# A change to a kernel

A Trainium2 kernel in raw Bass. Each change is traced through the code before it is run; then its result is given, and at the end why.

## The inputs

The reference program's inputs, by name, type and shape:

~~~text
L0_attn_a_hidden_states: float32 [8, 256, 256]
L0_attn_a_wq: float32 [256, 256]
L0_attn_a_wk: float32 [256, 256]
L0_attn_a_wv: float32 [256, 256]
L0_attn_a_wo: float32 [256, 256]
L0_attn_a_bern_u: float32 [1, 16]
L0_attn_b_wq: float32 [256, 3072]
L0_attn_b_wkv_a: float32 [256, 128]
L0_attn_b_wkv_b: float32 [64, 4096]
L0_attn_b_wo: float32 [2048, 256]
L0_attn_b_kv_norm_scale: float32 [64]
L0_ffn_W_gate: float32 [16, 256]
L0_ffn_W_qkv: float32 [768, 256]
~~~

## The kernel

This version passes the check below. Parts that the changes do not touch are left out, as marked.

~~~python
from contextlib import ExitStack
import concourse.bass as bass
from concourse import mybir
B, T, D, H = 8, 256, 256, 16
P = 128
NT = T // P
NC = D // P
HD = D // H
NOPE, ROPE, VD, LORA = 128, 64, 128, 64
QH = NOPE + ROPE
SB, RB = T // 10, T // 2
E_TOK = T - RB
# ... lines 13 to 21 left out
BIG = 1.0e4
# ... lines 23 to 27 left out
C_DESC = C_HM + NC * H
# ... lines 29 to 37 left out
W_PE = W_ABS + H * LORA
W_COLS = W_PE + H * ROPE
PV_SLOT, BACK_SLOT, DIVIDE_SLOT = 5, 6, 7
# ... lines 41 to 46 stand in the diff
    return 1 if h == H - 1 else h % 3
def before(h):
    for back in range(h - 1, h - H - 1, -1):
        if slot_of(back % H) == slot_of(h):
            return back + 1
def hybrid_layers_kernel(nc, x_in, a_wT, a_woT, a_u, f_wT, b_wqn, b_wqp, b_wkT, b_wvT, b_wo, b_wkva,
# ... lines 53 to 59 left out
    with ctx:
# ... lines 61 to 64 left out
        x_all = sb("x_all", [P, B * NT * D])
# ... lines 66 to 77 left out
        rope1 = sb("rope1", [P, NC, T])
        x_hi = sb("x_hi", [P, NC, TX], f32r)
        x_lo = sb("x_lo", [P, NC, TX], f32r)
        f_hi = sb("f_hi", [P, NC, F_COLS], f32r)
        f_lo = sb("f_lo", [P, NC, F_COLS], f32r)
        q_hi = sb("q_hi", [P, NC, T], f32r)
        q_lo = sb("q_lo", [P, NC, T], f32r)
# ... lines 85 to 99 left out
        arena = sb("arena", [P, ARENA])
        ident = cst[:, C_ID:C_ID + P]
        ps = [ctx.enter_context(nc.psum_tensor(f"bank{i}", [P, 512], f32)) for i in range(8)]
        ps_s, ps_t, ps_o, ps_a, ps_b = ps[0:3], ps[3:5], ps[5], ps[6], ps[7]
# ... lines 104 to 126 left out
        sa = signals("attn_a", "a", **HEADS16, hT=3, q_ps=1, qr_ps=1, q_rot1=1, q_rot2=1, q_f=1, k_ps=1, kr_ps=1,
                     k_rot1=1, k_rot2=1, k_f=1, k_hi=1, k_lo=1, q_last=2, e_ps=1, e_dve=11, e_exp=3, v_ps=1,
                     v_big=1, v_small=1, small_in=H // G, rep=2, yT_ps=NC, yT=NC, wo_ps=NT, guarded=8)
        sf = [signals("ffn", "f", **HEADS16, q_ps=1, gate_ps=1, k_ps=1, v_ps=1, gate=10, gate_exp=1, k_sel=2,
                      k48=3, kT_ps=1, k_stack=1, v_sel=2)]
        sf.append({**sf[0], "past": B})
        sm = signals("attn_b", "b", kva_ps=1, kva=3, rms=2, k_tok=2, kT_ps=1, kT=1, qa_ps=4, qa_out=4, qr_ps=4,
                     qr_dve=4, qr_out=4, qT_ps=8, qT_act=4, qT_dve=4, normed=2 * H, wo_ps=H // 2)
# ... lines 135 to 137 left out
        def wait_apart(eng, signal, value):
            value = value if isinstance(value, int) else eng.to_reg(value)
            eng.wait_ge(s_const, 48)
            eng.wait_ge(signal, value)
        def late_group(b, h, slot, first, work):
            g, rest = divmod(h - slot, G)
            if rest == 0:
                if g >= 0:
                    work(b, g)
                elif not first:
# ... lines 148 to 159 left out
        def halves(p):
            return p[:, :].rearrange("p (t d) -> p t d", t=2)
        scope_a, scope_b = ExitStack(), ExitStack()
        a_hi = sb("a_hi", [P, NC, A_COLS], f32r, scope_a)
        a_lo = sb("a_lo", [P, NC, A_COLS], f32r, scope_a)
        wo_a = sb("wo_a", [P, NC, D], f32, scope_a)
        ka_stack = [sb(f"ka_stack{i}", [STK, H, KA_PAD], f32r, scope_a) for i in range(2)]
        k_hi = sb("k_hi", [P, NC, KA_PAD], f32r, scope_a)
        k_lo = sb("k_lo", [P, NC, KA_PAD], f32r, scope_a)
        rep_hi = sb("rep_hi", [P, NC, P], f32r, scope_a)
        rep_lo = sb("rep_lo", [P, NC, P], f32r, scope_a)
        scope_a.close()
        wb_hi = sb("wb_hi", [P, NC, W_COLS], f32r, scope_b)
        wb_lo = sb("wb_lo", [P, NC, W_COLS], f32r, scope_b)
# ... lines 174 to 193 left out
        st_a, st_f = cut((NC, A_COLS), (NC, F_COLS))
        (pg, s_guard, rot1, rot2, krot1, krot2, q_f, k_f, v_big0, v_big1, v_blk0, v_blk1, psmT, e_row, e_s, q_bd,
         b_row, yT, guard_t, guard_z, inf_m, psm, hT) = cut(
            (2, NT, G, 160), (2, NT, 160), (NC, T), (NC, T), (NC, KA_PAD), (NC, KA_PAD), (NC, T), (NC, KA_PAD),
            (H, VC), (H, VC), (G, G, VC), (G, G, VC), (2, T), (KA,), (16,), (NC, H), (D,), (NC, T), (NT * D,),
            (NT * D,), (NT * D,), (2, NT, P), (NC, TX))
        v_big, v_blk = [v_big0, v_big1], [v_blk0, v_blk1]
        lg, g_s, g_d, g_e, g_eq, g_hot, g_hotv, g_pick, kv_sh = cut(
            (NT, H), (NT, 4), (NT, H), (NT, H), (NT, H), (NT, H), (NT, H), (NT, D), (NT, HD))
        st_wqn, st_wo, st_wk, st_wv, st_pe = cut((H, D), (H, D), (H, LORA), (H, LORA), (NC, W_ABS + H * ROPE))
# ... lines 204 to 209 stand in the diff
        def mm3(out_ap, lhs, rhs, stop=True):
            (lh, ll), (rh, rl) = lhs, rhs
            steps = [(l, r, c) for c in range(NC) for l, r in ((lh, rh), (lh, rl), (ll, rh))]
            for i, (l, r, c) in enumerate(steps):
                last = nc.tensor.matmul(out_ap, l(c), r(c), start=i == 0, stop=stop and i == len(steps) - 1)
# ... lines 215 to 226 stand in the diff
                v.bn_stats(stats[:, t, :], x_tile(b, t)).then_inc(s["stats"], 1)
            wait_apart(v, *at(s, "stats", b, 2))
            for t in range(NT):
                v.bn_aggr(mv[:, t, :], stats[:, t, :]).then_inc(s["stats"], 1)
        def pool_rstd(s, b):
            g = nc.gpsimd
            wait_apart(g, *at(s, "stats", b, 4))
            g.tensor_scalar(var_eps[:, :], mv[:, :, 1], EPS_LN, None, ALU.add).then_inc(s["rstd"], 1)
            g.wait_ge(*at(s, "rstd", b, 1))
            g.tensor_tensor(rstd[:, :], var_eps[:, :], expo[:, :], ALU.pow).then_inc(s["rstd"], 1)
# ... lines 237 to 244 left out
        def pe_transpose_x(s, b):
            nc.tensor.wait_ge(*at(s, "xn", b, 1))
            for c in range(NC):
                for t in range(NT):
                    last = nc.tensor.transpose(halves(ps_a)[:, c, t * P:(t + 1) * P], xn[:, t, c * P:(c + 1) * P],
                                               ident)
            last.then_inc(s["xT"], 1)
        def act_x_hi(s, b):
            nc.scalar.wait_ge(*at(s, "xT", b, 1))
            nc.scalar.activation(x_hi[:, :, 0:T], halves(ps_a), ACT.Copy).then_inc(s["x_hi"], 1)
        def dve_x_lo(s, b):
            nc.vector.wait_ge(*at(s, "x_hi", b, 1))
            nc.vector.tensor_tensor(x_lo[:, :, 0:T], halves(ps_a), x_hi[:, :, 0:T].bitcast(f32),
# ... lines 258 to 266 left out
        def copy_probs(eng, s, b, h, n, group, more=None):
            act = on_act(s, h)
            eng.wait_ge(*at(s, "pT_ps", b, h + 1))
            if more:
                more(ps_t[h % 2][:, T:2 * T])
            eng.wait_ge(*at(s, "o_ps", b, h // group + 1 - 8 // group))
# ... lines 273 to 306 left out
        def _(sp):
# ... lines 308 to 316 left out
            for b in range(1, B):
# ... lines 318 to 333 left out
            def move_a(b, par):
                put(b, (k_hi, k_lo), scr_k, ("k_hi", "k_lo"), sa, k_put, k_got, 3)
                sp.wait_ge(*at(sa, "scores", b, -H))
                for row, hl in enumerate((0, 1, 0)):
                    sp.dma_start(ka_stack[par][row * HD:(row + 1) * HD, :, :].bitcast(f32),
                                 scr_k[hl].rearrange("(h d) t -> d h t", d=HD)).then_inc(k_got, 16)
# ... lines 340 to 346 stand in the diff
                    put(b, (q_hi, q_lo), scr_q, ("q_hi", "q_lo"), s, q_put[i + 1], q_got[i + 1], 3)
                    get_q(b, par, s, i + 1)
                def store(b):
# ... lines 350 to 357 stand in the diff
                run_batches(sp, lambda: move(0, 0), batch)
                if i == 1:
                    store(B - 1)
            ffn(0)
            sp.wait_ge(*at(sf[0], "x_done", B - 1, 1))
# ... lines 363 to 368 left out
            sp.wait_ge(*at(sm, "x_done", B - 1, 1))
            ffn(1)
            sp.wait_ge(s_out, 16 * B)
        @blk.gpsimd
        def _(pool):
# ... lines 374 to 386 left out
            def residual(s, b, src, ready):
                pool.wait_ge(*ready)
                g.tensor_tensor(x_batch(b), x_batch(b), src, ALU.add).then_inc(s["x_done"], 1)
            y_flat = y[:, :, :].rearrange("p t d -> p (t d)")
            def sums_a(b, q):
                r1, r2, f, hi, lo = (rot1, rot2, q_f, q_hi, q_lo) if q else (krot1, krot2, k_f, k_hi, k_lo)
                n = "q" if q else "k"
                pool.wait_ge(*at(sa, n + "_rot1", b, 1))
                pool.wait_ge(*at(sa, n + "_rot2", b, 1))
                pool.wait_ge(*at(sa, n + "_hi", b, 0))
                if q:
                    pool.wait_ge(*at(sa, "q_last", b, 0))
                else:
                    pool.wait_ge(*at(sa, "e_ps", b, 0))
                g.tensor_tensor(f, r1, r2, ALU.add).then_inc(sa["q_f"] if q else sa["k_f"], 1)
                pool.wait_ge(*at(sa, n + "_hi", b, 1))
# ... lines 403 to 434 stand in the diff
                pool_rstd(sm, b)
                wait_apart(pool, *at(sm, "kva", b, 3))
                g.tensor_scalar(rms[:, :], sq_sum[:, :], 1.0 / LORA, EPS_RMS, ALU.mult, ALU.add).then_inc(sm["rms"], 1)
                pool.wait_ge(*at(sm, "rms", b, 1))
                g.tensor_tensor(rms[:, :], rms[:, :], expo[:, :], ALU.pow).then_inc(sm["rms"], 1)
                for i in range(4):
                    t, hh = i // 2, i % 2
                    pool.wait_ge(*at(sm, "qr_dve", b, i + 1))
                    pool.wait_ge(*at(sm, "qT_ps", b, 0))
                    g.tensor_tensor(q_tok[:, t, hh * 8:(hh + 1) * 8, LORA:P],
                                    rope1[:, :, :].rearrange("p c (e d) -> p (c e) d", d=ROPE),
# ... lines 446 to 452 stand in the diff
        def _(act):
            a = nc.scalar
# ... lines 455 to 460 left out
            def exps(s, b, h):
# ... lines 462 to 469 left out
                else:
                    act.wait_ge(*at(s, "pT_ps", b, h - 3))
                    bank = ps_s[slot_of(h)] if s["kind"] == "f" else ps_s[h % 2]
                    for t, (lo, n) in enumerate(((0, P), (2 * P if s["kind"] == "f" else P, 2 * P))):
                        kw = dict(accum_out=sums[:, h % 4, t:t + 1]) if s["kind"] == "b" else {}
# ... lines 475 to 489 stand in the diff
                                   (lambda half: act_yT(b - 1, YT_SLOTS.index(h), half)) if late else None)
                    if s["kind"] == "b":
                        if h % 2 == 0 and h > 0:
                            act_ctx(b, h // 2 - 1)
                    else:
                        late_group(b, h, PV_SLOT, first, lambda bb, g: act_oT(s, bb, g))
# ... lines 496 to 499 left out
            def first_a(b, par, h):
                if h == 2:
                    act.wait_ge(*at(sa, "hT", b, 3))
                    act.wait_ge(*at(sa, "x_lo", b, 0))
                    a.activation(x_hi[:, :, :], hT, ACT.Copy).then_inc(sa["x_hi"], 1)
                elif h == 6:
                    act.wait_ge(*at(sa, "v_ps", b, 0))
                    a.activation(rep_hi[:, :, :].rearrange("p c (g k) -> p c g k", g=G),
                                 hT[:, :, 0:VC].unsqueeze(2).to_broadcast([P, NC, G, VC]),
                                 ACT.Copy).then_inc(sa["rep"], 1)
                elif h in (7, 9):
                    n, f, hi, puts = ("k", k_f, k_hi, k_put) if h == 7 else ("q", q_f, q_hi, q_put[0])
                    act.wait_ge(*at(sa, n + "_f", b, 1))
                    act.wait_ge(*at(sa, n + "_lo", b, 0))
                    act.wait_ge(puts, b * 32)
                    a.activation(hi[:, :, :], f, ACT.Copy).then_inc(sa[n + "_hi"], 1)
                elif h == 11:
                    act.wait_ge(*at(sa, "e_dve", b, 1))
                    for i, (lo, hi) in enumerate(((0, 1), (1, RB), (RB, KA))):
                        a.activation(e_row[0:H, lo:hi], e_row[0:H, lo:hi], ACT.Exp, scale=-1.0,
                                     bias=e_s[0:H, 2:3], accum_out=e_s[0:H, 3 + i:4 + i]).then_inc(sa["e_exp"], 1)
                elif h == 15:
                    act.wait_ge(*at(sa, "v_ps", b, 1))
# ... lines 523 to 534 stand in the diff
                act_yT(B - 1, c, ps_t[c][:, T:2 * T])
            act.wait_ge(*at(sa, "x_done", B - 1, 1))
            def ffn(s, i):
                def step(b, par, h):
                    if h == 3:
                        act_x_hi(s, b)
                    elif h == 6:
                        act.wait_ge(*at(s, "q_ps", b, 1))
                        act.wait_ge(q_put[i + 1], b * 32)
                        a.activation(q_hi[:, :, :], halves(ps_b), ACT.Copy).then_inc(s["q_hi"], 1)
                    elif h == 7:
                        act.wait_ge(*at(s, "gate", b, 3))
                        a.activation(g_e, g_d, ACT.Exp).then_inc(s["gate_exp"], 1)
                    elif h == 11:
# ... lines 549 to 555 stand in the diff
            act.wait_ge(s_stage, 16 * 6)
            a.activation(wb_hi[:, :, 0:W_ABS], st_pe[:, :, 0:W_ABS], ACT.Copy).then_inc(b_hi, 1)
            a.activation(wb_hi[:, :, W_PE:W_COLS], st_pe[:, :, W_ABS:], ACT.Copy).then_inc(b_hi, 1)
# ... lines 559 to 562 left out
            def act_ctx(b, p):
                act.wait_ge(*at(sm, "o_ps", b, p + 1))
                act.wait_ge(*at(sm, "wo_ps", b, p - 1))
                a.activation(oT[:, p % 2, :], halves(ps_o)[:, p % 2, :], ACT.Copy).then_inc(sm["oT"], 1)
            def step_b(b, par, h):
                if h == 2:
                    act_x_hi(sm, b)
                for i in Q_SLOTS.get(h, ()):
                    if i % 2 == 0:
# ... lines 572 to 574 left out
                        a.activation(q_tok[:, t, hh * 8:(hh + 1) * 8, 0:LORA],
                                     ps_a[:, :].rearrange("p (h d) -> p h d", h=8), ACT.Copy).then_inc(sm["qa_out"], 1)
                if h == 9:
                    act.wait_ge(*at(sm, "kT_ps", b, 1))
                    a.activation(kbT[par][:, :], ps_a[:, 0:T], ACT.Copy, scale=SCALE_B).then_inc(sm["kT"], 1)
                for i in QT_SLOTS.get(h, ()):
# ... lines 581 to 588 stand in the diff
            ffn(sf[1], 1)
        @blk.vector
        def _(dve):
            v = nc.vector
            def link(s, name, b, n, ins, fixed=False):
                ins.then_inc(s[name], 1)
                if fixed:
                    wait_apart(dve, *at(s, name, b, n))
                else:
                    dve.wait_ge(*at(s, name, b, n))
            for m in v_sh:
                v.memset(m[:, :, :], 0.0).then_inc(s_dfill, 1)
            v.memset(big_pos[:, :], BIG)
            v.memset(big_neg[:, :], -BIG)
# ... lines 603 to 624 left out
            def maxima(s, b, h):
                dve.wait_ge(*at(s, "scores", b, h + 1))
                for t in range(NT):
                    nm = neg_max[:, h % 4, t:t + 1]
                    if s["kind"] == "a":
                        if t == 0:
                            dve.wait_ge(*at(s, "exp", b, h - 1))
                        last = v.tensor_scalar(s_guard[:, h % 2, t, 0:KA], halves(ps_s[slot_of(h)])[:, t, 0:KA],
# ... lines 633 to 638 left out
            def normalize_probs(b, h):
                dve.wait_ge(*at(sm, "exp", b, h + 1))
                link(sm, "normed", b, 2 * h + 1, v.reciprocal(inv_sum[:, h % 4, :], sums[:, h % 4, :]))
                for t, (lo, n) in enumerate(((0, P), (P, 2 * P))):
# ... lines 643 to 659 stand in the diff
                        dve.wait_ge(*at(s, "pT_ps", b, (g - 1) * G))
                        v.tensor_copy(psm[:, g % 2, :, :].rearrange("p t (j k) -> p t j k", j=G)[:, :, :, 0:SB],
                                      pg[:, g % 2, :, :, RB:KA]).then_inc(s["small_in"], 1)
                    if not on_act(s, h):
                        more = None
                        if s["kind"] == "a" and h % G == G - 1:
                            more = lambda half: copy_small(b, h // G, half)
                        elif s["kind"] == "a" and h in WO_SLOTS and not first:
                            more = lambda half: guard_nan(b - 1, WO_SLOTS.index(h), half)
                        copy_probs(dve, s, b, h, n, G, more)
                    if s["kind"] == "a" and h in GUARD_SLOTS and not first:
                        guard_inf(b - 1, GUARD_SLOTS.index(h))
                    if s["kind"] != "b":
                        late_group(b, h, DIVIDE_SLOT, first, lambda bb, g: divide(s, bb, g))
# ... lines 674 to 676 left out
            def guard_nan(b, t, half):
# ... lines 678 to 680 left out
                link(sa, "guarded", b, 2 * t + 1, v.tensor_scalar(guard_t[:, part], half, 0.0, None, ALU.max))
                v.scalar_tensor_tensor(guard_z[:, part], half, 0.0, guard_t[:, part],
                                       op0=ALU.min, op1=ALU.add).then_inc(sa["guarded"], 1)
# ... lines 684 to 692 left out
            def divide(s, b, g):
                if g == 0 and s["kind"] == "a":
                    dve.wait_ge(*at(s, "yT_ps", b, 0))
                elif g == 0:
# ... lines 697 to 704 stand in the diff
                if h == 0:
                    dve_stats(sa, b)
                    dve_normalize(sa, b)
# ... lines 708 to 717 stand in the diff
                    second = h % 2 == 0
                    r, bank = ((krot1, krot2) if h < 7 else (rot1, rot2))[second], (ps_a, ps_b)[second]
# ... lines 720 to 722 left out
                    v.tensor_tensor(r, halves(bank)[:, :, 0:n_t],
                                    cst[:, table:table + n_t].unsqueeze(1).to_broadcast([P, NC, n_t]),
                                    ALU.mult).then_inc(sa[n + ("_rot1", "_rot2")[second]], 1)
                elif h == 9:
                    dve.wait_ge(*at(sa, "q_f", b, 1))
                    dve.wait_ge(*at(sa, "e_ps", b, 0))
                    for c in range(NC):
# ... lines 730 to 733 left out
                    v.tensor_copy(rep_lo[:, :, :].rearrange("p c (g k) -> p c g k", g=G),
                                  x_lo[:, :, 0:VC].bitcast(f32).unsqueeze(2).to_broadcast([P, NC, G, VC])
# ... lines 736 to 740 left out
                elif h in (12, 13):
                    e = [e_s[0:H, i:i + 1] for i in range(16)]
                    step_n = lambda n, ins: link(sa, "e_dve", b, n, ins)
                    if h == 12:
                        dve.wait_ge(*at(sa, "e_exp", b, 3))
                        step_n(2, v.scalar_tensor_tensor(e[6], e[3], e[4], e[5], op0=ALU.add, op1=ALU.add))
# ... lines 747 to 749 left out
                        v.tensor_scalar(e[10], e[9], 1.0 / (T - E_TOK - 1), 1e-6, ALU.mult, ALU.add)\
# ... lines 751 to 759 left out
                elif h == 15:
                    dve.wait_ge(*at(sa, "v_big", b, 1))
                    for j in range(G):
                        rows = slice(j * VC, (j + 1) * VC)
# ... lines 764 to 771 stand in the diff
            for t in range(NT):
                guard_nan(B - 1, t, ps_t[t][:, T:2 * T])
            for i in range(4):
                guard_inf(B - 1, i)
            dve.wait_ge(*at(sa, "x_done", B - 1, 1))
            def ffn(s, i):
                def step(b, par, h):
                    gate = lambda n, ins: link(s, "gate", b, n, ins)
# ... lines 780 to 785 left out
                    elif h == 5:
                        dve.wait_ge(*at(s, "gate_ps", b, 1))
                        gate(1, v.tensor_copy(lg, ps_a[:, 0:NT * H].rearrange("p (t h) -> p t h", t=NT)))
# ... lines 789 to 792 left out
                    elif h == 6:
# ... lines 794 to 799 left out
                        v.tensor_tensor(q_lo[:, :, :], halves(ps_b), q_hi[:, :, :].bitcast(f32),
                                        ALU.subtract).then_inc(s["q_lo"], 1)
                    elif h == 7:
# ... lines 803 to 805 left out
                        v.tensor_tensor(g_pick.rearrange("p t (h d) -> p t h d", h=H),
                                        halves(ps_a).rearrange("p t (h d) -> p t h d", h=H),
                                        g_hot.unsqueeze(3).to_broadcast([P, NT, H, HD]), ALU.mult).then_inc(s["k_sel"], 1)
                    elif h == 8:
                        dve.wait_ge(*at(s, "k_sel", b, 1))
                        v.tensor_reduce(kv_sh, g_pick.rearrange("p t (h d) -> p t d h", h=H), AX.X,
                                        ALU.add).then_inc(s["k_sel"], 1)
                    elif h == 9:
# ... lines 814 to 816 left out
                        link(s, "k48", b, 1, v.tensor_scalar(k48[:, :, 0:HD], kv_sh, scale, None, ALU.mult))
# ... lines 818 to 821 left out
                        v.tensor_reduce(g_s[:, :, 2], g_e, AX.X, ALU.add).then_inc(s["gate"], 1)
# ... lines 823 to 827 left out
                    elif h == 12:
                        dve.wait_ge(*at(s, "gate", b, 10))
                        dve.wait_ge(*at(s, "v_ps", b, 1))
                        v.tensor_tensor(g_pick.rearrange("p t (h d) -> p t h d", h=H),
                                        halves(ps_a).rearrange("p t (h d) -> p t h d", h=H),
                                        g_hotv.unsqueeze(3).to_broadcast([P, NT, H, HD]), ALU.mult)\
                            .then_inc(s["v_sel"], 1)
                    elif h == 13:
                        dve.wait_ge(*at(s, "v_sel", b, 1))
# ... lines 837 to 843 stand in the diff
            dve.wait_ge(s_stage, 16 * 6)
            dve.wait_ge(b_hi, 2)
# ... lines 846 to 854 left out
            for i in range(4):
                dve.wait_ge(b_prep, i + 5)
                v.tensor_copy(m_vo[:, 2 * i:2 * i + 2, :], halves(ps[4 + i])).then_inc(b_mvo, 1)
# ... lines 858 to 868 left out
            def step_b(b, par, h):
# ... lines 870 to 875 left out
                elif h == 3:
                    dve.wait_ge(*at(sm, "kva_ps", b, 1))
                    link(sm, "kva", b, 1, v.tensor_copy(kva_tok[:, :, :], halves(ps_b)[:, :, 0:W_ABS]))
                    for t in range(NT):
                        lat = kva_tok[:, t, 0:LORA]
                        v.tensor_tensor_reduce(out=k_rot[:, 0, t, :], in0=lat, in1=lat, scale=1.0, scalar=0.0,
                                               op0=ALU.mult, op1=ALU.add,
                                               accum_out=sq_sum[:, t:t + 1]).then_inc(sm["kva"], 1)
                elif h == 5:
                    dve.wait_ge(*at(sm, "kva", b, 3))
                    link(sm, "k_tok", b, 1, rotary((k_rot[:, 0], k_rot[:, 1]), kva_tok[:, :, LORA:W_ABS],
                                                   cosb, sinb, NT))
                    v.tensor_tensor(kv_tok[par][:, :, LORA:W_ABS], k_rot[:, 0], k_rot[:, 1], ALU.add)
# ... lines 889 to 893 left out
                for i in Q_SLOTS.get(h, ()):
                    if i % 2 == 1:
                        dve.wait_ge(*at(sm, "qr_ps", b, i // 2 + 1))
                        dve.wait_ge(*at(sm, "qr_out", b, i // 2))
                        rotary([r[:, :, :].rearrange("p c (e d) -> p (c e) d", d=ROPE) for r in (rope1, rope2)],
                               ps_b[:, :].rearrange("p (h d) -> p h d", h=8), cosb[:, i // 4, :], sinb[:, i // 4, :],
                               8).then_inc(sm["qr_dve"], 1)
                for i in QT_SLOTS.get(h, ()):
# ... lines 902 to 909 stand in the diff
            dve.wait_ge(*at(sm, "x_done", B - 1, 1))
            ffn(sf[1], 1)
        @blk.tensor
        def _(pe):
# ... lines 914 to 921 left out
            def scores(s, b, par, h, i=0):
                if s["kind"] == "a":
# ... lines 924 to 927 left out
                    for t in range(NT):
                        last = mm(halves(ps_s[slot_of(h)])[:, t, 0:KA_PAD], q_stack[par][:, h, t * P:(t + 1) * P],
                                  ka_stack[par][:, h, :], start=True, stop=True)
                elif s["kind"] == "f":
# ... lines 932 to 935 left out
                    for t in range(NT):
                        o = halves(ps_s[slot_of(h)])[:, t, :]
                        mm(o, q_stack[par][:, h, t * P:(t + 1) * P], kf_stack[par][:, :], start=True, stop=True)
                        last = mask(o[:, t * P:(t + 1) * P])
                else:
# ... lines 941 to 945 left out
                    for t in range(NT):
                        o = ps_s[h % 2][:, t * P:t * P + (t + 1) * P]
# ... lines 948 to 962 stand in the diff
                        if h % G == G - 1:
                            more = lambda half: small_transposes(b, h // G, half)
                        elif h in YT_SLOTS and not first:
                            more = lambda half: transpose_y(b - 1, YT_SLOTS.index(h), half)
                        elif h in WO_SLOTS and not first:
                            more = lambda half: project_y(b - 1, WO_SLOTS.index(h), half)
                        pe_transpose_probs(s, b, h, [pg[:, h // G % 2, t, h % G, 0:P] for t in range(NT)], more)
                        late_group(b, h, PV_SLOT, first,
                                   lambda bb, g: outputs_a(bb, par if g * G + PV_SLOT < H else 1 - par, g))
                    elif s["kind"] == "f":
                        pe.wait_ge(*at(s, "exp", b, h + 1))
                        pe_transpose_probs(s, b, h, [probs[:, h % 4, k * P:(k + 1) * P] for k in range(3)])
                        late_group(b, h, PV_SLOT, first,
                                   lambda bb, g: outputs_f(s, bb, par if g * G + PV_SLOT < H else 1 - par, g))
                    else:
                        pe.wait_ge(*at(s, "normed", b, 2 * h + 2))
                        pe_transpose_probs(s, b, h, [probs[:, h % 4, k * P:(k + 1) * P] for k in range(3)])
                        if h % 2 == 0 and h:
                            attend_b(b, par, h // 2 - 1)
                        if h % 2 == 1 and h > 2:
                            project_b(b, (h - 3) // 2)
                    if s["kind"] != "b":
                        late_group(b, h, BACK_SLOT, first, lambda bb, g: pe_untranspose(s, bb, g))
# ... lines 986 to 994 left out
            def project_y(b, t, half):
                pe.wait_ge(*at(sa, "yT", b, NC))
                for c in range(NC):
                    last = mm(half, yT[:, c, t * P:(t + 1) * P], wo_a[:, c, :], start=c == 0, stop=c == NC - 1)
# ... lines 999 to 1012 left out
            def outputs_f(s, b, par, g):
# ... lines 1014 to 1017 left out
                for k, (lo, n) in enumerate(((0, T), (T, P))):
                    for j in range(G):
                        last = mm(ps_o[j * VC:(j + 1) * VC, T - n:T], v_sh[par][:, k, :],
                                  probsT[:, (g * G + j) % 8, lo:lo + n], start=k == 0, stop=k == 1,
# ... lines 1022 to 1029 stand in the diff
                if h == 1:
                    pe.wait_ge(*at(sa, "v_big", b, 0))
                    pe.wait_ge(*at(sa, "v_small", b, 0))
                    pe_transpose_x(sa, b)
                elif h in (4, 5, 6, 7):
# ... lines 1035 to 1041 left out
                    bank, w = (ps_a, ps_b)[h % 2], (2, 3, 0, 1)[h - 4]
                    lo, n_t = (T - RB, KA_PAD) if h < 6 else (0, T)
                    for c in range(NC):
                        last = mm3(halves(bank)[:, c, 0:n_t], cols(AW, w * D + c * P, P), cols(X, lo, n_t))
                    last.then_inc(sa[n], 1)
                elif h == 10:
                    pe.wait_ge(*at(sa, "k_f", b, 1))
                    pe.wait_ge(*at(sa, "q_last", b, 2))
                    for c in range(NC):
                        mm(ps_b[0:H, 0:KA_PAD], q_bd[:, c, :], k_f[:, c, :], start=c == 0, stop=c == NC - 1)
                    tok = tuple((lambda c, w=w: w[:, c, E_TOK:E_TOK + 1].to_broadcast([P, P])) for w in X)
                    mm3(ps_b[:, T:2 * T], tok, cols(AW, 4 * D, D)).then_inc(sa["e_ps"], 1)
                elif h == 14:
                    pe.wait_ge(*at(sa, "q_rot1", b, 1))
                    pe.wait_ge(*at(sa, "e_dve", b, 11))
                    pe.wait_ge(*at(sa, "rep", b, 2))
                    mm3(ps_a[:, 0:D], cols((rep_hi, rep_lo), 0, P), cols(AW, 4 * D, D))
# ... lines 1059 to 1066 stand in the diff
            for act in (True, False):
                pe.wait_ge(*copied(sa, B - 1, H - 1, act))
            for c in range(NC):
                transpose_y(B - 1, c, ps_t[c][:, T:2 * T])
            for t in range(NT):
                project_y(B - 1, t, ps_t[t][:, T:2 * T])
            pe.wait_ge(*at(sa, "x_done", B - 1, 1))
            def ffn(s, i):
                def step(b, par, h):
                    if h == 2:
                        pe.wait_ge(*at(s, "v_sel", b, 0))
                        pe_transpose_x(s, b)
                    elif h == 4:
                        pe.wait_ge(*at(s, "x_lo", b, 1))
                        for t in range(NT):
                            last = mm3(ps_a[:, t * H:(t + 1) * H], cols(X, t * P, P), cols(FW, F_G, H))
                        last.then_inc(s["gate_ps"], 1)
                        pe.wait_ge(*at(s, "k_stack", b, 0))
                        mm3(halves(ps_b)[:, 0, :], cols(FW, 0, P), cols(X, 0, T))
                    elif h == 5:
                        mm3(halves(ps_b)[:, 1, :], cols(FW, P, P), cols(X, 0, T)).then_inc(s["q_ps"], 1)
                    elif h == 6:
                        pe.wait_ge(*at(s, "gate", b, 1))
                        for t in range(NT):
                            last = mm3(halves(ps_a)[:, t, :], cols(X, t * P, P), cols(FW, F_K, D))
                        last.then_inc(s["k_ps"], 1)
                    elif h == 9:
                        pe.wait_ge(*at(s, "k_sel", b, 1))
                        for t in range(NT):
                            last = mm3(halves(ps_a)[:, t, :], cols(X, t * P, P), cols(FW, F_V, D))
                        last.then_inc(s["v_ps"], 1)
                    elif h == 10:
                        pe.wait_ge(*at(s, "q_lo", b, 1))
                        wait_apart(pe, *at(s, "k48", b, 3))
                        for t in range(NT):
# ... lines 1102 to 1108 stand in the diff
            ffn(sf[0], 0)
            pe.wait_ge(s_stage, 16 * 6)
            for i in range(4):
# ... lines 1112 to 1125 left out
            def attend_b(b, par, p):
                pe_wait_copies(sm, b, 2 * p, 2)
                pe.wait_ge(*at(sm, "oT", b, p))
                for k, (lo, n) in enumerate(((0, T), (T, P))):
                    for j in range(2):
                        last = mm(halves(ps_o)[j * LORA:(j + 1) * LORA, p % 2, T - n:T], kv_tok[par][:, k, 0:LORA],
# ... lines 1132 to 1134 left out
            def project_b(b, p):
# ... lines 1136 to 1138 left out
                for t in range(NT):
                    last = mm(halves(ps_s[2])[:, t, :], oT[:, p % 2, t * P:(t + 1) * P], m_vo[:, p, :],
                              start=p == 0 and t == 0, stop=p == H // 2 - 1, skip_group_check=True)
                last.then_inc(sm["wo_ps"], 1)
            def step_b(b, par, h):
# ... lines 1144 to 1146 left out
                elif h == 3:
                    pe.wait_ge(*at(sm, "x_lo", b, 1))
                    pe.wait_ge(*at(sm, "qT_act", b, 0))
                    for t in range(NT):
                        last = mm3(halves(ps_b)[:, t, 0:192], cols(X, t * P, P), cols(WB, 0, 192))
                    last.then_inc(sm["kva_ps"], 1)
                for i in Q_SLOTS.get(h, ()):
# ... lines 1154 to 1159 left out
                    mm3((ps_a, ps_b)[rot][:, :], cols(X, t * P, P), cols(WB, (W_ABS, W_PE)[rot] + hh * 512, 512))\
                        .then_inc((sm["qa_ps"], sm["qr_ps"])[rot], 1)
                if h == 9:
                    pe.wait_ge(*at(sm, "qa_out", b, 4))
                    pe.wait_ge(*at(sm, "k_tok", b, 2))
                    for t in range(NT):
                        last = transpose(ps_a[:, t * P:(t + 1) * P], kv_tok[par][:, t, :], ident)
                    last.then_inc(sm["kT_ps"], 1)
                for i in QT_SLOTS.get(h, ()):
# ... lines 1169 to 1175 left out
                    for j in range(2):
                        for t in range(NT):
# ... lines 1178 to 1185 stand in the diff
            pe.wait_ge(*at(sm, "x_done", B - 1, 1))
            ffn(sf[1], 1)
def constants():
# ... lines 1189 to 1203 left out
    for t in range(NC):
# ... lines 1205 to 1217 left out
def kernel(**inputs):
# ... lines 1219 to 1249 left out
    out = nc.dram_tensor("out", (B, T, D), mybir.dt.float32, kind="ExternalOutput").ap()
# ... lines 1251 to 1253 left out
~~~

## The check

Each version is built for the chip and then run in the instruction-level simulator with its race detector on. The run must end, and the outputs must be finite and agree with the reference within bounds. A version can fail by a data race, a semaphore race, a deadlock, NaN or inf, wrong values, a read of memory that it has not written, or a refusal by the build. The simulator fills memory that was never written with NaN and refuses most reads of bytes that still belong to an earlier tile.

## Change 1, to the kernel above

~~~diff
--- before.py
+++ after.py
@@ -41,6 +41,7 @@
 YT_SLOTS, WO_SLOTS, GUARD_SLOTS = (4, 5), (6, 8), (9, 10, 11, 12)
 Q_SLOTS = {4: (0, 1), 5: (2,), 6: (3, 4), 7: (5,), 8: (6, 7)}
 QT_SLOTS = {10: (0, 1), 11: (2,), 12: (3, 4), 13: (5,), 14: (6,), 15: (7,)}
+AHEAD = {"a": 8, "f": 6, "b": 0}
 def lead(kind):
     return 1 if kind == "b" else 2
 def slot_of(h):
@@ -204,6 +205,7 @@
         qT0, qT1, q_tok = cut((H, T), (H, T), (NT, H, P))
         qT = [qT0, qT1]
         rope2 = y
+        h_pos = rope1
         X, AW, FW, WB = (x_hi, x_lo), (a_hi, a_lo), (f_hi, f_lo), (wb_hi, wb_lo)
         def cols(pair, lo, n):
             return tuple((lambda c, w=w: w[:, c, lo:lo + n]) for w in pair)
@@ -215,12 +217,26 @@
             return last
         def run_batches(eng, first, body):
             first()
-            body(0, 0, True, False)
-            with eng.Fori(0, B // 2 - 1) as pair:
+            body(0, 0, True, 2)
+            with eng.Fori(0, B // 2 - 2) as pair:
                 b = pair * 2 + 1
-                body(b, 1, False, False)
-                body(b + 1, 0, False, False)
-            body(B - 1, 1, False, True)
+                body(b, 1, False, 2)
+                body(b + 1, 0, False, 2)
+            body(B - 3, 1, False, 2)
+            body(B - 2, 0, False, 1)
+            body(B - 1, 1, False, 0)
+        def prepare(kind, b, par, h, left, step):
+            slot = h + AHEAD[kind]
+            if slot < H:
+                if left >= 1:
+                    step(b + 1, 1 - par, slot)
+            elif left >= 2:
+                step(b + 2, par, slot - H)
+        def prepare_first(kind, step):
+            for slot in range(H):
+                step(0, 0, slot)
+            for slot in range(AHEAD[kind]):
+                step(1, 1, slot)
         def dve_stats(s, b):
             v = nc.vector
             for t in range(NT):
@@ -340,7 +356,7 @@
                 put(b, (q_hi, q_lo), scr_q, ("q_hi", "q_lo"), sa, q_put[0], q_got[0], 3)
                 get_q(b, par, sa, 0)
             run_batches(sp, lambda: move_a(0, 0),
-                        lambda b, par, first, last: None if last else move_a(b + 1, 1 - par))
+                        lambda b, par, first, left: move_a(b + 1, 1 - par) if left else None)
             def ffn(i):
                 s = sf[i]
                 def move(b, par):
@@ -350,8 +366,8 @@
                     sp.wait_ge(*at(s, "x_done", b, 1))
                     sp.dma_start(out[ds(b, 1)].rearrange("o (t p) d -> p (o t) d", p=P),
                                  x_batch(b).rearrange("p (t d) -> p t d", t=NT)).then_inc(s_out, 16)
-                def batch(b, par, first, last):
-                    if not last:
+                def batch(b, par, first, left):
+                    if left:
                         move(b + 1, 1 - par)
                     if i == 1 and not first:
                         store(b - 1)
@@ -403,32 +419,45 @@
                 pool.wait_ge(q_put[0] if q else k_put, b * 32)
                 g.tensor_tensor(lo[:, :, :], f, hi[:, :, :].bitcast(f32), ALU.subtract)\
                     .then_inc(sa["q_lo"] if q else sa["k_lo"], 1)
-            def first_a(b):
-                pool_rstd(sa, b)
+            def x_lo_a(b):
                 pool.wait_ge(*at(sa, "x_hi", b, 1))
                 g.tensor_tensor(x_lo[:, :, :], hT[:, :, :], x_hi[:, :, :].bitcast(f32), ALU.subtract)\
                     .then_inc(sa["x_lo"], 1)
-                sums_a(b, False)
-                sums_a(b, True)
             def residual_a(b):
                 residual(sa, b, guard_z, at(sa, "guarded", b, 8))
-            def batch_a(b, par, first, last):
-                if not last:
-                    first_a(b + 1)
+            def first_a():
+                pool_rstd(sa, 0)
+                x_lo_a(0)
+                sums_a(0, False)
+                sums_a(0, True)
+                pool_rstd(sa, 1)
+                x_lo_a(1)
+                sums_a(1, False)
+            def batch_a(b, par, first, left):
+                if left >= 1:
+                    sums_a(b + 1, True)
+                if left >= 2:
+                    pool_rstd(sa, b + 2)
+                    x_lo_a(b + 2)
                 if not first:
                     residual_a(b - 1)
-            run_batches(pool, lambda: first_a(0), batch_a)
+                if left >= 2:
+                    sums_a(b + 2, False)
+            run_batches(pool, first_a, batch_a)
             residual_a(B - 1)
             pool.wait_ge(*at(sa, "x_done", B - 1, 1))
             def ffn(s):
                 def residual_f(b):
                     residual(s, b, y_flat, at(s, "y", b, 3 * H // G))
-                def batch(b, par, first, last):
-                    if not last:
-                        pool_rstd(s, b + 1)
+                def first_f():
+                    pool_rstd(s, 0)
+                    pool_rstd(s, 1)
+                def batch(b, par, first, left):
                     if not first:
                         residual_f(b - 1)
-                run_batches(pool, lambda: pool_rstd(s, 0), batch)
+                    if left >= 2:
+                        pool_rstd(s, b + 2)
+                run_batches(pool, first_f, batch)
                 residual_f(B - 1)
             ffn(sf[0])
             def first_b(b):
@@ -446,7 +475,7 @@
                                     rope2[:, :, :].rearrange("p c (e d) -> p (c e) d", d=ROPE),
                                     ALU.add).then_inc(sm["qr_out"], 1)
             run_batches(pool, lambda: first_b(0),
-                        lambda b, par, first, last: None if last else first_b(b + 1))
+                        lambda b, par, first, left: first_b(b + 1) if left else None)
             pool.wait_ge(*at(sm, "x_done", B - 1, 1))
             ffn(sf[1])
         @blk.scalar
@@ -475,15 +504,14 @@
                         last = a.activation(probs[:, h % 4, t * P:t * P + n], bank[:, lo:lo + n], ACT.Exp,
                                             bias=neg_max[:, h % 4, t:t + 1], **kw)
                 last.then_inc(s["exp"], 1)
-            def heads(s, b, par, first, last, n, step):
+            def heads(s, b, par, first, left, n, step):
                 for h in range(H):
                     ahead = h + lead(s["kind"])
                     if ahead < H:
                         exps(s, b, ahead)
-                    elif not last:
+                    elif left:
                         exps(s, b + 1, ahead - H)
-                    if not last:
-                        step(b + 1, 1 - par, h)
+                    prepare(s["kind"], b, par, h, left, step)
                     if on_act(s, h):
                         late = s["kind"] == "a" and h in YT_SLOTS and not first
                         copy_probs(act, s, b, h, n, 2 if s["kind"] == "b" else G,
@@ -523,12 +551,11 @@
                     a.activation(v_big[par][:, :, 0:HD], halves(ps_a)[:, 1, :].rearrange("p (h d) -> p h d", h=H),
                                  ACT.Copy).then_inc(sa["v_big"], 1)
             def start(s, step):
-                for h in range(H):
-                    step(0, 0, h)
+                prepare_first(s["kind"], step)
                 for h in range(lead(s["kind"])):
                     exps(s, 0, h)
-            def batch_a(b, par, first, last):
-                heads(sa, b, par, first, last, T, first_a)
+            def batch_a(b, par, first, left):
+                heads(sa, b, par, first, left, T, first_a)
             run_batches(act, lambda: start(sa, first_a), batch_a)
             act_oT(sa, B - 1, H // G - 1)
             for c in range(NC):
@@ -549,7 +576,7 @@
                         act.wait_ge(*at(s, "kT_ps", b, 1))
                         a.activation(kf_stack[par][0:3 * HD, :], ps_b[0:3 * HD, 0:T], ACT.Copy).then_inc(s["k_stack"], 1)
                 run_batches(act, lambda: start(s, step),
-                            lambda b, par, first, last: heads(s, b, par, first, last, 3 * P, step))
+                            lambda b, par, first, left: heads(s, b, par, first, left, 3 * P, step))
                 act_oT(s, B - 1, H // G - 1)
                 act.wait_ge(*at(s, "x_done", B - 1, 1))
             ffn(sf[0], 0)
@@ -581,8 +608,8 @@
                     if i % 2 == 0:
                         act.wait_ge(*at(sm, "qT_ps", b, i + 1))
                         a.activation(qT[par][:, 2 * i:2 * i + 2, :], halves(ps_b), ACT.Copy).then_inc(sm["qT_act"], 1)
-            def batch_b(b, par, first, last):
-                heads(sm, b, par, first, last, 3 * P, step_b)
+            def batch_b(b, par, first, left):
+                heads(sm, b, par, first, left, 3 * P, step_b)
                 act_ctx(b, H // 2 - 1)
             run_batches(act, lambda: start(sm, step_b), batch_b)
             act.wait_ge(*at(sm, "x_done", B - 1, 1))
@@ -643,17 +670,16 @@
                     p = probs[:, h % 4, lo:lo + n]
                     last = v.tensor_scalar(p, p, inv_sum[:, h % 4, t:t + 1], None, ALU.mult)
                 last.then_inc(sm["normed"], 1)
-            def heads(s, b, par, first, last, n, step):
+            def heads(s, b, par, first, left, n, step):
                 for h in range(H):
                     ahead = h + lead(s["kind"])
                     if ahead < H:
                         maxima(s, b, ahead)
-                    elif not last:
+                    elif left:
                         maxima(s, b + 1, ahead - H)
                     if s["kind"] == "b":
                         normalize_probs(b, h)
-                    if not last:
-                        step(b + 1, 1 - par, h)
+                    prepare(s["kind"], b, par, h, left, step)
                     if s["kind"] == "a" and h % G == G - 2:
                         g = h // G
                         dve.wait_ge(*at(s, "exp", b, h + 2))
@@ -697,8 +723,7 @@
                     dve.wait_ge(*at(s, "x_done", b, 0))
                 dve_divide(s, b, g)
             def start(s, step):
-                for h in range(H):
-                    step(0, 0, h)
+                prepare_first(s["kind"], step)
                 for h in range(lead(s["kind"])):
                     maxima(s, 0, h)
             def step_a(b, par, h):
@@ -708,10 +733,10 @@
                 elif h == 1:
                     dve.wait_ge(*at(sa, "xT", b, 1))
                     dve.wait_ge(*at(sa, "x_lo", b, 0))
-                    link(sa, "hT", b, 1, v.tensor_scalar(guard_t, ps_a[:, :], 0.0, BIG, ALU.max, ALU.min))
+                    link(sa, "hT", b, 1, v.tensor_scalar(h_pos[:, :, :], halves(ps_a), 0.0, BIG, ALU.max, ALU.min))
                     link(sa, "hT", b, 2,
                          v.scalar_tensor_tensor(hT[:, :, 0:T], halves(ps_a), 0.0,
-                                                guard_t.rearrange("p (c t) -> p c t", c=NC), op0=ALU.min, op1=ALU.add))
+                                                h_pos[:, :, :], op0=ALU.min, op1=ALU.add))
                     v.tensor_copy(hT[:, :, T:TX], hT[:, :, 0:TX - T]).then_inc(sa["hT"], 1)
                 elif h in (5, 6, 7, 8):
                     n, n_t = ("k", KA_PAD) if h < 7 else ("q", T)
@@ -764,8 +789,8 @@
                         last = v.tensor_copy(v_blk[par][rows, :, j, 0:HD],
                                              ps_a[rows, 0:D].rearrange("p (g j d) -> p g j d", g=G, j=G)[:, :, j, :])
                     last.then_inc(sa["v_small"], 1)
-            def batch_a(b, par, first, last):
-                heads(sa, b, par, first, last, T, step_a)
+            def batch_a(b, par, first, left):
+                heads(sa, b, par, first, left, T, step_a)
             dve.wait_ge(s_x, 16 * B)
             run_batches(dve, lambda: start(sa, step_a), batch_a)
             divide(sa, B - 1, H // G - 1)
@@ -837,7 +862,7 @@
                         v.tensor_reduce(v_sh[par][:, :, 0:HD], g_pick.rearrange("p t (h d) -> p t d h", h=H), AX.X,
                                         ALU.add).then_inc(s["v_sel"], 1)
                 run_batches(dve, lambda: start(s, step),
-                            lambda b, par, first, last: heads(s, b, par, first, last, 3 * P, step))
+                            lambda b, par, first, left: heads(s, b, par, first, left, 3 * P, step))
                 divide(s, B - 1, H // G - 1)
                 dve.wait_ge(*at(s, "x_done", B - 1, 1))
             ffn(sf[0], 0)
@@ -902,8 +927,8 @@
                     if i % 2 == 1:
                         dve.wait_ge(*at(sm, "qT_ps", b, i + 1))
                         v.tensor_copy(qT[par][:, 2 * i:2 * i + 2, :], halves(ps_a)).then_inc(sm["qT_dve"], 1)
-            def batch_b(b, par, first, last):
-                heads(sm, b, par, first, last, 3 * P, step_b)
+            def batch_b(b, par, first, left):
+                heads(sm, b, par, first, left, 3 * P, step_b)
                 dve.wait_ge(*at(sm, "wo_ps", b, H // 2))
                 v.tensor_tensor(x_batch(b), ps_s[2][:, :], x_batch(b), ALU.add).then_inc(sm["x_done"], 1)
             run_batches(dve, lambda: start(sm, step_b), batch_b)
@@ -948,15 +973,14 @@
                         mm(o, qT[par][:, h, t * P:(t + 1) * P], kbT[par][:, 0:(t + 1) * P], start=True, stop=True)
                         last = mask(o[:, t * P:(t + 1) * P])
                 last.then_inc(s["scores"], 1)
-            def heads(s, b, par, first, last, step, i=0):
+            def heads(s, b, par, first, left, step, i=0):
                 for h in range(H):
                     ahead = h + lead(s["kind"]) + 1
                     if ahead < H:
                         scores(s, b, par, ahead, i)
-                    elif not last:
+                    elif left:
                         scores(s, b + 1, 1 - par, ahead - H, i)
-                    if not last:
-                        step(b + 1, 1 - par, h)
+                    prepare(s["kind"], b, par, h, left, step)
                     if s["kind"] == "a":
                         pe.wait_ge(*at(s, "exp", b, h + 1))
                         more = None
@@ -1022,8 +1046,7 @@
                                   skip_group_check=True)
                 last.then_inc(s["o_ps"], 1)
             def start(s, step, i=0):
-                for h in range(H):
-                    step(0, 0, h)
+                prepare_first(s["kind"], step)
                 for h in range(lead(s["kind"]) + 1):
                     scores(s, 0, 0, h, i)
             def step_a(b, par, h):
@@ -1059,8 +1082,8 @@
                     mm3(ps_a[:, D:2 * D], cols(X, P, P), cols(AW, 4 * D, D), stop=False)
                     mm(ps_a[:, D:2 * D], cst16[:, D:D + P], b_row[0:H, :], start=False, stop=True)\
                         .then_inc(sa["v_ps"], 1)
-            def batch_a(b, par, first, last):
-                heads(sa, b, par, first, last, step_a)
+            def batch_a(b, par, first, left):
+                heads(sa, b, par, first, left, step_a)
             run_batches(pe, lambda: start(sa, step_a), batch_a)
             outputs_a(B - 1, 1, H // G - 1)
             pe_untranspose(sa, B - 1, H // G - 1)
@@ -1102,7 +1125,7 @@
                             last = transpose(ps_b[0:3 * HD, t * P:(t + 1) * P], k48[:, t, :].bitcast(f32), ident)
                         last.then_inc(s["kT_ps"], 1)
                 run_batches(pe, lambda: start(s, step, i),
-                            lambda b, par, first, last: heads(s, b, par, first, last, step, i))
+                            lambda b, par, first, left: heads(s, b, par, first, left, step, i))
                 outputs_f(s, B - 1, 1, H // G - 1)
                 pe_untranspose(s, B - 1, H // G - 1)
                 pe.wait_ge(*at(s, "x_done", B - 1, 1))
@@ -1178,8 +1201,8 @@
                             last = transpose(halves((ps_b, ps_a)[i % 2])[:, j, t * P:(t + 1) * P],
                                              q_tok[:, t, 2 * i + j, :], ident)
                     last.then_inc(sm["qT_ps"], 1)
-            def batch_b(b, par, first, last):
-                heads(sm, b, par, first, last, step_b)
+            def batch_b(b, par, first, left):
+                heads(sm, b, par, first, left, step_b)
                 attend_b(b, par, H // 2 - 1)
                 project_b(b, H // 2 - 1)
             run_batches(pe, lambda: start(sm, step_b), batch_b)
~~~

### Trace

1. Hunks in order.
- `AHEAD`: 8 slots for "a", 6 for "f", 0 for "b".
- `h_pos = rope1`: a new name for an SBUF buffer `[P, NC, T]`.
- `run_batches`: `last` becomes `left`; the loop makes 2 trips instead of 3, and batches 5, 6, 7 stand outside. `prepare` and `prepare_first` are added.
- SP: lambdas and `batch` test `left`; no change of order.
- Pool: `first_a` is split into `x_lo_a` and two `sums_a`; residuals move; `ffn` primes two `pool_rstd`.
- ACT, DVE, PE: `heads` calls `prepare`, `start` calls `prepare_first`.
- DVE `step_a`, slot 1: `guard_t` becomes `h_pos`.

2. Loop coverage with B=8. `body(0,0,True,2)`; pair 0 gives b=1,2; pair 1 gives b=3,4; then 5 (par 1, left 2), 6 (par 0, left 1), 7 (par 1, left 0). Every batch runs once and parity alternates. For "a", `prepare_first` does steps 0..15 of batch 0 and 0..7 of batch 1. Batch 0 heads 0..7 do batch 1 slots 8..15; heads 8..15 do batch 2 slots 0..7 with `par` 0. At b=5, heads 8..15 do batch 7 slots 0..7 with par 1. At b=6, heads 0..7 do batch 7 slots 8..15 and the rest nothing, since `left >= 2` is false. At b=7 nothing. Each (batch, slot) pair occurs once. For "f" the split is at head 10: b=5 ends with batch 7 slots 0..5, b=6 does 6..15. For "b" `slot = h`, so the old sequence returns.

3. On each engine the sequence of steps, taken alone, is still batch by batch and slot by slot. Buffers and banks that only steps use (`x_hi`, `x_lo`, `xn`, `hT`, `ps_a`, `ps_b`, `krot`, `rot`) therefore meet the same waits in the same order. What can break is a buffer shared with heads, a parity buffer written earlier, or the order on Pool and SP.

4. Shared buffer: is `guard_t` still touched by a step? `guard_nan(b-1)` writes it at DVE heads 6 and 8, and `guard_inf` runs at heads 9..12. Slot 1 of b+2 is now at head 9, before that head's `guard_inf`. With the old operand it could have overwritten values between the two guard stages (the body of `guard_inf` is left out). The new line `v.tensor_scalar(h_pos[:, :, :], halves(ps_a), ...)` avoids that.

5. Is `h_pos` free and legal? `rope1` is 2×256 elements, the same 512 as `ps_a`; `halves(ps_a)` is `[P,2,256]`, so shapes agree. Each DVE operation has one PSUM input, within the Trainium skill's PSUM limit of one PSUM tensor for VectorE. The printed uses of `rope1` otherwise are `rotary` on DVE and `first_b` on Pool, both in the "b" layer after `x_done` waits of earlier layers. The write is followed by `link(sa, "hT", b, 1, ...)`, which waits before the second operation reads it; the second `link` waits before anything else runs. The write-before-read holds.

6. Parity buffers in "a". `v_big[1-par]` and `v_blk[1-par]` for b+1 are now written at head 7 instead of 15. Last readers are `outputs_a(b-1, 1-par, 3)`: `late_group` with `divmod(h-5,4)` puts group 3 of b-1 at PE head 1. The writers wait on `v_ps` of b+1, directly or, for `v_small`, through `v_big`; its matmuls are slot 14, PE head 6. The Trainium skill states that matmuls complete in program order, so `v_ps` implies the old reads are finished.

7. Parity buffers in "f". `kf_stack[1-par]` is written at slot 11, head 5, after `kT_ps` (PE slot 10, head 4); the last scores of b-1 were issued at head 12 of b-1. `v_sh[1-par]` is written at slot 13, head 7, after `v_sel` 1, which waits `v_ps` from PE slot 9, head 3. Group 3 of b-1 in `outputs_f` is PE head 1. Head 3 is later, so the write is ordered by two heads; a lead of 9 would not have left this gap.

8. Stacks filled by SP. `move_a(b+1)` waits `at(sa, "scores", b, -H)` before `ka_stack`, so all scores of b-1 are complete. The wait inside `get_q` is left out. Even so, q of b+1 comes from `q_ps`: in "f" PE slot 5 is head 15 of b-1, while `scores(b-1,15)` is issued at head 12. For "a", `q_ps` and `qr_ps` come from PE slots at heads 14 and 15. PE order covers both. `k_hi` of b+2 (ACT head 15) waits `k_put` ≥ (b+2)·32, so put b+1 has completed.

9. Pool order in "a", batch b: `sums_a(b+1,True)`, `pool_rstd(b+2)`, `x_lo_a(b+2)`, `residual_a(b-1)`, `sums_a(b+2,False)`. Their suppliers are DVE slot 8 at head 0 and ACT slot 9 at head 1; DVE slot 0 at head 8; ACT slot 2 at head 10; `guarded` 8 at DVE head 12; DVE slot 6 at head 14 and ACT slot 7 at head 15. The sequence rises with the heads. Could an engine need a later Pool item early? DVE slot 0 at head 8 needs `rstd`, second in the list; PE slots 4..7 need `x_lo`, third; ACT slot 7 needs `k_f`, last, at head 15. `sums_a(b+2,False)` waits `e_ps` of b+1, PE slot 10 at head 2. No cycle.

10. Start-up in "a". Pool runs batch 0 wholly, then rstd 1, `x_lo` 1, k sums 1, matching slots 0..7 of batch 1. ACT slot 7 of batch 1 waits `k_put` ≥ 32, given by `move_a(0,0)`, which SP runs first. `e_ps` of batch 0 comes from PE slot 10 in `prepare_first`. No step waits for an `exp` or `scores` in the printed lines.

11. Pool order in "f": `residual_f(b-1)`, then `pool_rstd(b+2)`. Would the reverse matter? DVE `divide` with g=0 waits `x_done` of b-1 at head 7, while stats of b+2 come at slot 0, head 10. With rstd first that would be a cycle; the diff puts residual first, and its `y` comes from `divide` group 3 of b-1 at DVE head 3. Closed. `rstd` of b+1 was taken in the batch before, and batches 0 and 1 in `first_f`.

12. Head against step at the batch seam, "f": DVE head 14 calls `maxima(b+1,0)` before slot 4 and needs PE `scores(b+1,0)` at head 13. That needs q of b+1 (slot 6, head 0) and `k_stack` (slot 11, head 5). PE slot 4 at head 14 needs `x_lo` of b+2, which follows ACT slot 3, head 13; the lines that produce it on DVE are left out, but its slot precedes or equals the consumer's, as the unchanged step order requires. For "a", q of b+1 is ready from head 1, well before head 13. Semaphore counts stay monotone and each wait names the batch it serves. SP's `store(b-1)` waits `x_done` of b-1, met by head 3 or so of batch b.

13. The PSUM side: heads in the printed lines use `ps_s`, `ps_t`, `ps_o`; steps use `ps_a`, `ps_b`. The shift mixes no banks. The left-out body of `pe_untranspose` is not guessed at.

14. No fault was found. The riskiest new access is the earlier write of `v_sh[1-par]` by DVE, ordered by `dve.wait_ge(*at(s, "v_sel", b, 1))` through `v_ps` behind the PE's `outputs_f` of b-1. The `guard_t` collision is closed by `h_pos`. The forecast is that the version passes; the remaining risk lies in left-out waits.

Verdict before the run: it passes the check (chance of passing: 82 in 100).

### Result

The version passed the check. It also gave the right result on a Trainium2 chip.

## Why change 1 passed

A near version failed with a data race:

~~~text
RaceCondition: Single-core race (core 0)
WRITE(arena) without proper synchronization with prior op READ(arena) which is DVE instruction #223, but this WRITE is only synchronized with DVE instructions through #222.
Prior Instruction I-5538 : DVE TensorScalarPtr wait:S[attn_a_guarded]>=R[DVE_tmp_5535] out=[dt.float32@arena_set+10185:[[12544, 128], [1, 256]]] in=[dt.float32@bank3_set+256:[[512, 128], [1, 256]], 0, dt.float32@arena_set+9673:[[12544, 128], [1, 256]]] op0=AluOpType.min reverse0=False op1=AluOpType.add reverse1=False apply_transpose=False is_tensor_scalar_addr=False is_scalar_tensor_tensor=True is_tensor_tensor_scan=False negate_second_output=False  update:S[attn_a_guarded]++1
[cut]
~~~

From that version to this one:

~~~diff
--- before.py
+++ after.py
@@ -206,4 +206,5 @@
         qT = [qT0, qT1]
         rope2 = y
+        h_pos = rope1
         X, AW, FW, WB = (x_hi, x_lo), (a_hi, a_lo), (f_hi, f_lo), (wb_hi, wb_lo)
         def cols(pair, lo, n):
@@ -733,8 +734,8 @@
                     dve.wait_ge(*at(sa, "xT", b, 1))
                     dve.wait_ge(*at(sa, "x_lo", b, 0))
-                    link(sa, "hT", b, 1, v.tensor_scalar(guard_t, ps_a[:, :], 0.0, BIG, ALU.max, ALU.min))
+                    link(sa, "hT", b, 1, v.tensor_scalar(h_pos[:, :, :], halves(ps_a), 0.0, BIG, ALU.max, ALU.min))
                     link(sa, "hT", b, 2,
                          v.scalar_tensor_tensor(hT[:, :, 0:T], halves(ps_a), 0.0,
-                                                guard_t.rearrange("p (c t) -> p c t", c=NC), op0=ALU.min, op1=ALU.add))
+                                                h_pos[:, :, :], op0=ALU.min, op1=ALU.add))
                     v.tensor_copy(hT[:, :, T:TX], hT[:, :, 0:TX - T]).then_inc(sa["hT"], 1)
                 elif h in (5, 6, 7, 8):
~~~

It could most easily have broken at DVE head 9. `AHEAD` 8 puts slot 1 of batch b+2 there, just after `guard_nan(b - 1, 1, half)` at head 8.

The second operation of `guard_nan`, the `scalar_tensor_tensor`, reads `guard_t` and only increments `guarded`; nothing in `guard_nan` waits for it. The near version's slot 1 wrote its `tensor_scalar` into that same `guard_t`.

The message fits. I-5538, DVE #223, has `op0` min and `op1` add, reads `bank3` at +256 (`ps_t[0]`, used at even heads) and arena at 9673, and increments `attn_a_guarded`. The later write is ordered only through #222, likely the linked `tensor_scalar` of the same `guard_nan`. The writing instruction is cut off, but the two versions differ only in the buffer of slot 1, so it is slot 1's `tensor_scalar`. The head 6 call is unlikely, because the head 8 `link` waits for `guarded` 3, which covers it.

`h_pos = rope1` removes the pair: `rope1` has its own `sb` allocation outside the arena, and its other printed users are in the "b" layer. Both `link` waits order its write, its read and its next reuse.

In the kernel before the change slot 1 ran at head 1 of the next batch. Between head 8 and that point DVE waited on later operations of its own, among them the `link` of `step_n(2, ...)` in slot 12 and the `stats` waits of slot 0, and these cover the read. With a lead of 8, slot 12 runs at head 4 and slot 0 at head 8 before `copy_probs`, so neither lies between `guard_nan` and head 9. The deciding rule, that issue order on DVE does not count by itself, comes from the message.

The trace in hindsight. Step 4 decided it, with step 5: it put slot 1 of b+2 at head 9 and saw that `h_pos` leaves `guard_t` alone. Step 4 rested on the left-out `guard_inf`, though; the printed reader is the second operation of `guard_nan` at head 8, which nothing there waits for. Step 14 ranked `v_sh` as the riskiest access, while the near run points to `guard_t`.

The group heads in steps 6, 7 and 11 take G as 4, whose definition is left out. Step 12 assumed the slot that produces `x_lo`, and step 13 left `pe_untranspose` open. The pass settles these doubts for this version in the simulator, and the reported chip run gave the right result. The near version on a chip: not run.

To carry over. When a software pipeline's lead is lengthened, check each scratch buffer shared by the moved step and the steady loop: find the last reader before the step's new position and a wait that covers that reader itself, not only the operation before it on the same engine.
